# A change to a kernel

A Trainium2 kernel in raw Bass. Each change is traced through the code before it is run; then its result is given, and at the end why.

## The inputs

From the reference program:

~~~python
kernel_name = 'mk_xattn_ffn_d4_seqx_r8_31d0da'
~~~

The reference program's inputs, by name, type and shape:

~~~text
x: float32 [128, 64, 128]
ctx_768: float32 [128, 64, 96]
L0_xattn_Wq: float32 [128, 1024]
L0_xattn_Wk: float32 [96, 1024]
L0_xattn_Wv: float32 [96, 1024]
L0_xattn_Wo: float32 [1024, 128]
L0_xattn_bo: float32 [128]
L0_ffn_shared_w1: float32 [256, 128]
L0_ffn_shared_w2: float32 [128, 256]
L0_ffn_expert_w1: float32 [8, 256, 128]
L0_ffn_expert_w2: float32 [8, 128, 256]
L0_ffn_router_w: float32 [8, 128]
L0_ffn_ln_gamma: float32 [128]
L0_ffn_ln_beta: float32 [128]
L1_xattn_Wq: float32 [128, 128]
L1_xattn_bq: float32 [128]
L1_xattn_Wk: float32 [96, 128]
L1_xattn_bk: float32 [128]
L1_xattn_Wv: float32 [96, 128]
L1_xattn_bv: float32 [128]
L1_xattn_Wo: float32 [128, 128]
L1_xattn_bo: float32 [128]
L1_ffn_w1: float32 [128, 512]
L1_ffn_b1: float32 [512]
L1_ffn_w2: float32 [512, 128]
L1_ffn_b2: float32 [128]
L2_xattn_Wq: float32 [128, 1024]
L2_xattn_Wk: float32 [96, 1024]
L2_xattn_Wv: float32 [96, 1024]
L2_xattn_Wo: float32 [1024, 128]
L2_xattn_bo: float32 [128]
L2_ffn_m1: float32 [128, 64]
L2_ffn_m2: float32 [64, 8, 64]
L2_ffn_mb: float32 [8, 64]
L2_ffn_w1: float32 [128, 8, 64]
L2_ffn_w2: float32 [64, 8, 128]
L2_ffn_b2: float32 [128]
L3_xattn_w_q: float32 [128, 1024]
L3_xattn_w_k: float32 [96, 1024]
L3_xattn_w_v: float32 [96, 1024]
L3_xattn_w_out: float32 [1024, 128]
L3_xattn_b_out: float32 [128]
L3_ffn_gate_w: float32 [8, 128]
L3_ffn_experts_gate_up: float32 [8, 352, 128]
L3_ffn_experts_down: float32 [8, 128, 176]
L3_ffn_shared_gate_w: float32 [352, 128]
L3_ffn_shared_up_w: float32 [352, 128]
L3_ffn_shared_down_w: float32 [128, 352]
L3_ffn_shared_expert_gate_w: float32 [1, 128]
~~~

## The kernel

This version passes the check below. Parts that the changes do not touch are left out, as marked.

~~~python
from contextlib import ExitStack
import numpy as np
import concourse.bass as bass
from concourse import mybir
F32 = mybir.dt.float32
F32R = mybir.dt.float32r
ALU = mybir.AluOpType
ACT = mybir.ActivationFunctionType
AX = mybir.AxisListType
P = 128
D = 128
CTX = 96
# ... lines 13 to 38 left out
        self.psum = ctx.enter_context(nc.psum_tensor("bank", [P, 8, 512], F32))
        self.bank = [self.psum[:, i, :] for i in range(8)]
        self.ahead = Ahead(self, ctx)
class Ahead:
    def __init__(self, c, ctx):
# ... lines 44 to 67 left out
        def cols(n, rows=P):
            taken_cols[0] += n
            return second[0:rows, taken_cols[0] - n:taken_cols[0]]
        self.narrow = {n: cols(w, rows) for n, w, rows in (
# ... lines 72 to 105 left out
    def quantise(self, dve):
# ... lines 107 to 119 left out
        for m, rows in ((0, 18), (1, 9)):
            width = 18 * P // rows
            W, Q = (a.rearrange("p a b -> p (a b)").rearrange("p (r w) -> p r w", r=rows)
                    for a in (self.natural[m], self.quant[m]))
            s, r = self.scales[:, m, 0:rows], self.inverse[:, 0:rows]
            bc = (lambda rows, width: lambda a: a.unsqueeze(2).to_broadcast([P, rows, width]))(rows, width)
            def small(W=W, s=s, r=r, width=width):
                link(vector.tensor_reduce(s, W, axis=AX.X, op=ALU.add, apply_absolute_value=True))
                dve.wait_ge(self.quantised, count[0])
                link(vector.tensor_scalar(s, s, 1.0 / width, 1e-5, ALU.mult, ALU.max))
                dve.wait_ge(self.quantised, count[0])
                return vector.reciprocal(r, s)
            steps += [
                linked(m, small),
                linked(None, lambda W=W, Q=Q, r=r, bc=bc: vector.tensor_tensor(Q, W, bc(r), ALU.mult)),
                linked(None, lambda Q=Q: vector.tensor_scalar(Q, Q, 12582912.0, 12582912.0, ALU.add, ALU.subtract)),
                linked(None, lambda Q=Q: vector.tensor_scalar(Q, Q, -1.0, 1.0, ALU.max, ALU.min)),
            ]
            if m == 1:
                steps += [
                    linked(None, lambda Q=Q, s=s, bc=bc: vector.tensor_tensor(Q, Q, bc(s), ALU.mult)),
                    linked(None, lambda Q=Q, W=W: vector.tensor_tensor(Q, Q, W, ALU.subtract)),
# ... lines 142 to 158 left out
def normalise_group(nc, dve, c, j, xh_ready, xt_done):
    dve.wait_ge(xt_done, j)
    for t in range(j % NG * G, j % NG * G + G):
        last = nc.vector.tensor_scalar(c.xh[:, t % G, :], c.x[:, t, :], c.stats[:, t, 0:1], c.rstd[:, t:t + 1],
                                       ALU.subtract, ALU.mult)
    last.then_inc(xh_ready, 1)
def scale_group(nc, c, j, xh_ready):
    for t in range(j % NG * G, j % NG * G + G):
        last = nc.scalar.activation(c.xh[:, t % G, :], c.x[:, t, :], ACT.Identity, scale=c.rstd[:, t:t + 1],
# ... lines 168 to 172 left out
        last = nc.tensor.transpose(bank[:, t * P:(t + 1) * P], c.xh[:, t, :], c.ident[:, :])
    last.then_inc(xt_done, 1)
def keep_transposed(nc, act, c, bank, j, slot, xt_done, xT_ready, affine=None):
# ... lines 176 to 178 left out
    else:
        nc.scalar.activation(c.xT[slot][:, :], bank[:, :], ACT.Identity, scale=affine[:, 0:1], bias=affine[:, 1:2])\
            .then_inc(xT_ready, 1)
def split_transposed(nc, dve, c, j, slot, xT_ready, xT_split):
# ... lines 183 to 185 left out
    nc.vector.tensor_tensor(c.xT_lo[slot][:, :], c.xT[slot][:, :], c.xT_hi[slot][:, :].bitcast(F32), ALU.subtract)\
# ... lines 187 to 193 left out
def split_for_next(nc, dve, c, xT_ready, split_done):
# ... lines 195 to 197 left out
    nc.vector.tensor_tensor(c.xT_lo[0][:, :], c.xT[0][:, :], c.xT_hi[0][:, :].bitcast(F32), ALU.subtract)\
# ... lines 199 to 215 left out
        last = nc.vector.bn_stats(c.bn[:, t, :], c.x[:, i * G + t, :])
# ... lines 217 to 220 left out
        last = nc.vector.bn_aggr(c.group_stats[:, t, :], c.bn[:, t, :])
# ... lines 222 to 224 left out
class TokenScales:
    def __init__(self, c, tag, sb, sem, tiles=(0, NT), twice=False):
        self.c, self.twice, self.tiles = c, twice, slice(*tiles)
# ... lines 228 to 234 left out
    def steps(self, dve):
# ... lines 236 to 245 left out
        def refine(n):
            dve.wait_ge(self.root_ready, n + 1)
            link(vector.reciprocal(r, root))
            link(vector.tensor_tensor(newton, r, r, ALU.mult))
            link(vector.tensor_tensor(newton, newton, var, ALU.mult))
            link(vector.tensor_scalar(newton, newton, -0.5, 1.5, ALU.mult, ALU.add))
            link(vector.tensor_tensor(r, r, newton, ALU.mult))
        def middle():
            refine(0)
            link(vector.tensor_copy(self.first[:, :], r))
            link(vector.tensor_tensor(newton, r, r, ALU.mult))
            link(vector.tensor_tensor(newton, newton, variance, ALU.mult))
            vector.tensor_scalar(var, newton, EPS, None, ALU.add).then_inc(self.sums_ready, 1)
        def end():
            refine(int(self.twice))
            if self.twice:
                link(vector.tensor_tensor(r, r, self.first[:, :], ALU.mult))
            vector.scalar_tensor_tensor(out=c.offset[:, self.tiles], in0=c.stats[:, self.tiles, 0], scalar=-1.0, in1=r,
                                        op0=ALU.mult, op1=ALU.mult).then_inc(self.ready, 1)
# ... lines 265 to 272 left out
def split_context(nc, pool, c, ct, ct_hi, ct_lo, j, slot, turn, ct_in, ct_split):
    pool.wait_ge(ct_in[slot], 16 * (turn + 1))
    nc.gpsimd.tensor_tensor(ct_hi[slot][:, :], ct[slot][:, :], c.one[0:CTX, :].to_broadcast([CTX, GT]), ALU.mult)\
        .then_inc(ct_split, 1)
    pool.wait_ge(ct_split, 2 * j + 1)
    nc.gpsimd.tensor_tensor(ct_lo[slot][:, :], ct[slot][:, :], ct_hi[slot][:, :].bitcast(F32), ALU.subtract)\
# ... lines 279 to 285 left out
def wide_attention(c, tag, heads, dh, scale):
    nc, dram = c.nc, c.dram
    K, Q, NS = CTX, heads // 4, NG * (heads // 4)
    paired = dh == SEQ
    rows = P if paired else K
    with ExitStack() as st:
        sb, sem0 = phase(nc, st)
        sem = lambda name: sem0(f"{name}_{tag}")
        if not paired:
            wv, wo = sb(f"wv{tag}", [dh, heads, K]), sb(f"wo{tag}", [dh, heads, D])
        M1, M2, M3 = (sb(f"M{n}{tag}", [P, heads, D], F32R) for n in (1, 2, 3))
        if paired:
            wv, wo, wq, wk = c.ahead.wv, c.ahead.wo, c.ahead.wq, c.ahead.wk
            q_hi, q_lo = (sb(f"wq{n}{tag}", [D, heads * dh], F32R) for n in ("_hi", "_lo"))
            k_hi, k_lo = (sb(f"wk{n}{tag}", [K, heads * dh], F32R) for n in ("_hi", "_lo"))
        else:
            wq, wk = sb(f"wq{tag}", [dh, heads, D]), sb(f"wk{tag}", [dh, heads, K])
            A_hi, A_lo = (sb(f"A{n}{tag}", [P, heads, K], F32R) for n in ("_hi", "_lo"))
# ... lines 304 to 307 left out
        ct_lo = [sb(f"ct_lo{s}{tag}", [K, GT], F32R) for s in range(2)] if paired else None
        proj = sb(f"proj{tag}", [rows, 4, GT])
# ... lines 310 to 316 left out
        fold_bank = c.bank[0:4] if paired else (c.bank[1], c.bank[3])
# ... lines 318 to 320 left out
        folded, hi_kept, lo_kept, stack_kept = sem("folded"), sem("hi_kept"), sem("lo_kept"), sem("stack_kept")
# ... lines 322 to 345 left out
        with nc.Block() as block:
            @block.sync
            def _(sp):
                def load_x(q):
                    part = slice(q * NT // 4, (q + 1) * NT // 4)
# ... lines 351 to 377 left out
            def _(pool):
# ... lines 379 to 381 left out
                def stack_context(j, slot):
                    A, B, C = raw[slot]
                    pool.wait_ge(ct_in[slot], 48 * (j // 2 + 1))
                    def high_part(part, high):
                        nc.gpsimd.tensor_tensor(high[:, :], part[:, :], c.one[:, :].to_broadcast([P, part.shape[1]]), ALU.mult)\
                            .then_inc(ct_split, 1)
                    high_part(A, T1[slot])
                    if paired:
                        pool.wait_ge(ct_split, parts * j + 1)
                        nc.gpsimd.tensor_tensor(ct_lo[slot][:, :], A[0:K, :], T1[slot][0:K, :].bitcast(F32), ALU.subtract)\
# ... lines 392 to 394 left out
                    for n, (part, high, rows) in enumerate(((A, T1[slot], slice(96, P)), (B, T2[slot], slice(64, P)))):
                        pool.wait_ge(ct_split, parts * (j + 1) - 2 + n)
                        nc.gpsimd.tensor_tensor(high[rows, :], part[rows, :], high[rows, :].bitcast(F32), ALU.subtract)\
# ... lines 398 to 401 left out
                def multiply(n, slot):
                    pool.wait_ge(inv_ready, n + 1)
                    nc.gpsimd.tensor_tensor(segments(prob[:, slot, :]), segments(prob[:, slot, :]),
                                            per_segment(inv[:, slot, :]), ALU.mult).then_inc(prob_ready, 1)
# ... lines 406 to 418 left out
            def _(pe):
# ... lines 420 to 424 left out
                for r in range(rounds):
                    for u in range(4):
                        h = r * 4 + u
                        if not paired:
                            nc.tensor.matmul(c.bank[2 * r][:, u * K:(u + 1) * K], wq[:, h, :], wk[:, h, :],
                                             start=True, stop=True)
                        last = nc.tensor.matmul(fold_bank[r][0:K, u * D:(u + 1) * D], wv[:, h, :], wo[:, h, :],
                                                start=True, stop=True)
                    last.then_inc(folded, 1)
                if paired:
                    pe.wait_ge(lo_kept, 2)
                else:
                    pe.wait_ge(lo_kept, rounds)
                    pe.wait_ge(ident_in, 16)
                    transpose_group(nc, pe, c, xt_bank, 0, xh_ready, xt_done)
                def projection(m, i, slot, k, u, step):
                    x_parts = c.xT_hi[slot][:, :], c.xT_lo[slot][:, :]
                    ct_parts = (T1[slot][0:K, :], ct_lo[slot][:, :]) if paired else None
                    out = rot.bank(step, f"P{u}")[0:rows, :]
                    if not paired:
                        last = product(nc, out, (A_hi[:, 4 * k + u, :], A_lo[:, 4 * k + u, :]), x_parts)
                    elif u % 2 == 0:
                        cols = slice((2 * k + u // 2) * P, (2 * k + u // 2 + 1) * P)
                        last = product(nc, out, (q_hi[:, cols], q_lo[:, cols]), x_parts)
                    else:
                        cols = slice((2 * k + u // 2) * P, (2 * k + u // 2 + 1) * P)
                        last = product(nc, out, (k_hi[:, cols], k_lo[:, cols]), ct_parts)
                    last.then_inc(P_done, 1)
                def value(m, slot, k, u, step):
                    heads_of = slice(4 * k, 4 * k + 4)
                    tok = slice(u * P, (u + 1) * P)
                    for n, (tokens, weights) in enumerate(((T1, M1), (T2, M2))):
# ... lines 457 to 459 left out
                def values_rest(slot, k, step, pair):
                    for u in (2 * pair, 2 * pair + 1):
                        band = slice(32 * u, 32 * u + 32)
                        nc.tensor.matmul(rot.bank(step, f"V{u}")[:, :], T3[slot][band, :],
                                         M3[band, 4 * k:4 * k + 4, :].rearrange("p h d -> p (h d)"), start=False, stop=True,
                                         skip_group_check=True).then_inc(V_done, 1)
                def transposed_probs(n, half, prob_slot, step):
                    if half == 0:
                        pe.wait_ge(prob_ready, n + 1)
                    for u in range(4):
                        cols = slice((4 * half + u) * P, (4 * half + u + 1) * P)
# ... lines 471 to 495 left out
                def scores(m, i, slot, k):
                    for p in range(2):
                        for t in range(4):
                            for b in range(2):
                                for h in range(2):
                                    tok = slice((2 * t + b) * SEQ, (2 * t + b + 1) * SEQ)
                                    ctx = 4 * (t // 2) + 2 * b + t % 2
                                    ctx = slice(ctx * SEQ, (ctx + 1) * SEQ)
                                    out = s_bank[b * SEQ:(b + 1) * SEQ, h, (4 * p + t) * SEQ:(4 * p + t + 1) * SEQ]
                                    if paired:
                                        hr = slice(h * SEQ, (h + 1) * SEQ)
                                        last = nc.tensor.matmul(out, proj[hr, 2 * p, tok], proj[hr, 2 * p + 1, ctx],
                                                                start=True, stop=True)
                                    else:
                                        last = nc.tensor.matmul(out, proj[:, 2 * h + p, tok], raw[slot][0][0:K, ctx],
# ... lines 511 to 574 left out
            def _(act):
                if not paired:
                    first_scales.root(act)
                def keep_folded(r):
                    act.wait_ge(folded, r + 1)
                    hs = slice(r * 4, (r + 1) * 4)
                    if not paired:
                        nc.scalar.activation(A_hi[:, hs, :], c.bank[2 * r][:, 0:4 * K].rearrange("p (h k) -> p h k", h=4),
                                             ACT.Copy, scale=scale).then_inc(hi_kept, 1)
                    nc.scalar.activation(M1[0:K, hs, :], fold_bank[r][0:K, :].rearrange("p (h d) -> p h d", h=4),
                                         ACT.Copy).then_inc(hi_kept, 1)
                if paired:
                    act.wait_ge(w_in, 64)
                    nc.scalar.activation(q_hi[:, :], wq[:, :], ACT.Copy).then_inc(hi_kept, 1)
                    nc.scalar.activation(k_hi[:, :], wk[:, :], ACT.Copy).then_inc(hi_kept, 1)
                keep_folded(0)
                keep_folded(1)
                if paired:
                    keep_folded(2)
                    keep_folded(3)
                    scales.root(act)
                else:
                    keep_transposed(nc, act, c, xt_bank, 0, 0, xt_done, xT_ready)
                def keep_projection(m, u, step):
                    act.wait_ge(P_done, 4 * m + u + 1)
                    nc.scalar.activation(proj[:, u, :], rot.bank(step, f"P{u}")[0:rows, :], ACT.Copy,
                                         scale=scale if paired and u % 2 == 0 else 1.0).then_inc(P_kept, 1)
                def keep_value(m, u, step):
                    act.wait_ge(V_done, 4 * m + u + 1)
                    nc.scalar.activation(values[:, m % 3, u, :, :].rearrange("p h d -> p (h d)"),
                                         rot.bank(step, f"V{u}")[:, :], ACT.Copy).then_inc(Veven_kept, 1)
                def keep_probs(n, half, step):
                    act.wait_ge(T_done, 2 * n + half + 1)
                    nc.scalar.activation(probT[:, 4 * half:4 * half + 4, :].rearrange("p s q -> p (s q)"),
                                         rot.bank(step, f"T{half}")[:, :], ACT.Copy).then_inc(T_kept, 1)
                def exponentials(n, prob_slot):
                    act.wait_ge(S_read, n + 2)
                    nc.scalar.activation(prob[:, prob_slot, :], prob[:, prob_slot, :], ACT.Exp).then_inc(exp_done, 1)
                def group(i, slot):
                    for k in range(Q):
                        m, step = i * Q + k, slot * Q + k
                        older = k >= 2 or started(i, 1)
                        keep_projection(m, 0, step)
                        keep_projection(m, 1, step)
                        if older:
                            keep_probs(m - 2, 0, step)
                        if k or started(i, 1):
                            exponentials(m - 1, (step - 1) % 2)
                        if older:
                            keep_probs(m - 2, 1, step)
                        keep_projection(m, 2, step)
                        if k == Q - 1:
                            affine = c.ahead.affine if tag == "L0" and i == NG - 1 else None
                            if affine is not None:
                                act.wait_ge(c.ahead.small_in, 64)
                            keep_transposed(nc, act, c, xt_bank, i + 1, 1 - slot, xt_done, xT_ready, affine)
                        keep_projection(m, 3, step)
                        keep_value(m, 0, step)
                        keep_value(m, 2, step)
                        if not paired and m == 4:
                            scales.root(act)
                        if m == next_at + 1:
                            next_scales.root(act)
                        if m == next_at + 3 and next_scales.twice:
                            next_scales.root(act, 1)
                straight(group)
                for n in (NS - 2, NS - 1):
                    if n == NS - 1:
                        exponentials(NS - 1, 1)
                    for half in range(2):
                        keep_probs(n, half, (n + 2) % (2 * Q))
            @block.vector
            def _(dve):
                def stats_of_loaded(first, end):
                    for i in range(first, end):
                        if i % 4 == 0:
                            dve.wait_ge(x_in[i // 4], 16)
                        take_stats(nc, dve, c, i, ld_bn_done, ld_stats_done)
                    nc.vector.memset(c.spacer[:, :], 0.0).then_inc(loaded_stats, 1)
                    dve.wait_ge(loaded_stats, (end - 1) // 3)
                if not paired:
                    stats_of_loaded(0, 4)
                    for scale_step in first_scales.steps(dve):
# ... lines 658 to 683 stand in the diff
                        .then_inc(lo_kept, 1)
# ... lines 685 to 697 stand in the diff
                    nc.vector.tensor_reduce(neg_max[:, prob_slot, :], segments(s_bank.rearrange("p h c -> p (h c)")),
                                            axis=AX.X, op=ALU.max, negate=True).then_inc(max_ready, 1)
                    dve.wait_ge(max_ready, n + 1)
                    nc.vector.tensor_tensor(segments(prob[:, prob_slot, :]), segments(s_bank.rearrange("p h c -> p (h c)")),
                                            per_segment(neg_max[:, prob_slot, :]), ALU.add).then_inc(S_read, 1)
                def totals(n, prob_slot):
                    dve.wait_ge(exp_done, n + 1)
                    nc.vector.tensor_reduce(total[:, prob_slot, :], segments(prob[:, prob_slot, :]), axis=AX.X,
                                            op=ALU.add).then_inc(total_ready, 1)
                    dve.wait_ge(total_ready, n + 1)
                    nc.vector.reciprocal(inv[:, prob_slot, :], total[:, prob_slot, :]).then_inc(inv_ready, 1)
                def keep_value(m, u, step):
                    dve.wait_ge(V_done, 4 * m + u + 1)
                    nc.vector.tensor_copy(values[:, m % 3, u, :, :].rearrange("p h d -> p (h d)"),
                                          rot.bank(step, f"V{u}")[:, :]).then_inc(Vodd_kept, 1)
                def add_output(i):
                    dve.wait_ge(O_done, (i + 1) * Q)
                    xg = c.x[:, bass.ts(i, G), :].rearrange("p (u t) d -> p t u d", u=2)
                    nc.vector.tensor_tensor(xg, o_bank[:, :, 0:2 * D].rearrange("p t (u d) -> p t u d", u=2), xg, ALU.add)\
                        .then_inc(out_read, 1)
                def finish(i):
                    xg = c.x[:, bass.ts(i, G), :]
                    dve.wait_ge(out_read, i + 2)
                    nc.vector.tensor_tensor(xg, xg, bo[:, :].unsqueeze(1).to_broadcast([P, G, D]), ALU.add)\
                        .then_inc(x_done, 1)
                    dve.wait_ge(x_done, i + 1)
                    take_stats(nc, dve, c, i, bn_done, stats_done)
                next_steps = next_scales.steps(dve)
                aside = c.ahead.quantise(dve) if tag == "L0" else []
                def group(i, slot):
                    for k in range(Q):
                        m, step = i * Q + k, slot * Q + k
                        if k or started(i, 1):
                            maxima(m - 1, (step - 1) % 2)
                        if paired and i == 0 and k in (1, 2):
                            keep_rest(k + 1)
                        if not paired and m < 4:
                            stats_of_loaded(4 + 3 * m, 7 + 3 * m)
                        if not paired and m in (3, 5):
                            scale_steps.pop(0)()
                        if m >= next_at and (m - next_at) % 2 == 0 and next_steps:
                            next_steps.pop(0)()
                        if i >= 2 and aside:
                            aside.pop(0)()
                        if k == Q - 2:
                            normalise_group(nc, dve, c, i + 1, xh_ready, xt_done)
                        if Q > 2 and k == 2 and started(i, 1):
                            finish(i - 1)
                        if Q == 2 and k == 0 and started(i, 2):
                            finish(i - 2)
                        if k or started(i, 1):
                            totals(m - 1, (step - 1) % 2)
                        keep_value(m, 1, step)
                        if k == Q - 1:
                            split_transposed(nc, dve, c, i + 1, 1 - slot, xT_ready, xT_split)
                        keep_value(m, 3, step)
                        if k == 1 and started(i, 1):
                            add_output(i - 1)
                straight(group)
                maxima(NS - 1, 1)
                totals(NS - 1, 1)
                if Q == 2:
                    finish(NG - 2)
                else:
                    normalise_group(nc, dve, c, NG + 1, xh_ready, xt_done)
                add_output(NG - 1)
                finish(NG - 1)
def narrow_attention(c, tag, heads, dh, scale):
    nc, dram = c.nc, c.dram
    K, Q, R, W = CTX, 4, 4, dh + 1
    NS = NG * Q
    with ExitStack() as st:
        sb, sem0 = phase(nc, st)
        sem = lambda name: sem0(f"{name}_{tag}")
        wq, wk, wv, wo, bq, bk, bv, bo, band_mask = (c.ahead.narrow[n] for n in ("wq", "wk", "wv", "wo", "bq", "bk", "bv", "bo",
                                                                                 "mask"))
        wq_hi, wq_lo = sb("nwq_hi", [D, P], F32R), sb("nwq_lo", [D, P], F32R)
        wk_hi, wk_lo = sb("nwk_hi", [K, P], F32R), sb("nwk_lo", [K, P], F32R)
        bo_all = sb("nbo_all", [P, D])
        ct = [sb(f"nct{s}", [K, GT]) for s in range(2)]
        ct_hi, ct_lo = ([sb(f"nct{n}{s}", [K, GT], F32R) for s in range(2)] for n in ("_hi", "_lo"))
# ... lines 779 to 814 left out
        with nc.Block() as block:
# ... lines 816 to 822 left out
            def _(pool):
                nc.gpsimd.memset(values[:, :, :, :, :], 1.0).then_inc(ones_set, 1)
                split_context(nc, pool, c, ct, ct_hi, ct_lo, 0, 0, 0, ct_in, ct_split)
                def split_tokens(j, slot):
                    pool.wait_ge(xT_ready, j + 1)
                    nc.gpsimd.tensor_tensor(c.xT_hi[slot][:, :], c.xT[slot][:, :], c.one[:, :].to_broadcast([P, GT]),
                                            ALU.mult).then_inc(xT_split, 1)
                    pool.wait_ge(xT_split, 2 * j + 1)
                    nc.gpsimd.tensor_tensor(c.xT_lo[slot][:, :], c.xT[slot][:, :], c.xT_hi[slot][:, :].bitcast(F32),
                                            ALU.subtract).then_inc(xT_split, 1)
                def mask_queries(j, slot):
                    pool.wait_ge(q_kept, j + 1)
                    for k in range(Q):
                        nc.gpsimd.tensor_tensor(qm[:, slot, k, :], qT[:, :], band_mask[:, k:k + 1].to_broadcast([P, GT]),
                                                ALU.mult).then_inc(qm_ready, 1)
# ... lines 838 to 858 left out
            def _(pe):
# ... lines 860 to 878 left out
                def scores(k, slot):
                    for j in range(2):
                        for t in range(G):
                            for b in range(2):
                                tok = slice((2 * t + b) * SEQ, (2 * t + b + 1) * SEQ)
                                ctx = 4 * (t // 2) + 2 * b + t % 2
                                ctx = slice(ctx * SEQ, (ctx + 1) * SEQ)
                                for r in range(2):
                                    band = slice((2 * (k // 2) + r) * 32, (2 * (k // 2) + r + 1) * 32)
# ... lines 888 to 1064 left out
            def _(dve):
# ... lines 1066 to 1068 left out
                for n, (w, hi, lo) in enumerate(((wq, wq_hi, wq_lo), (wk, wk_hi, wk_lo))):
                    nc.vector.tensor_copy(hi[:, :], w[:, :]).then_inc(w_split, 1)
                    dve.wait_ge(w_split, 2 * n + 1)
                    nc.vector.tensor_tensor(lo[:, :], w[:, :], hi[:, :].bitcast(F32), ALU.subtract)\
# ... lines 1073 to 1085 left out
                def normalise_output(j):
# ... lines 1087 to 1090 left out
                    nc.vector.tensor_tensor(out_n[:, :, :].rearrange("p t (g d) -> p t g d", d=dh), o[:, :, :, 0:dh],
                                            inv[:, :, :].unsqueeze(3).to_broadcast([P, 2, 2 * heads, dh]), ALU.mult)\
# ... lines 1093 to 1124 left out
        self.engine, self.sem, self.base, self.per, self.n = engine, sem, i * per, per, 0
# ... lines 1126 to 1131 left out
class Experts:
    def __init__(self, c, tag, E, F, gated, paired, router_width, chain_length, norm_twice=False):
        self.norm_twice = norm_twice
        self.c, self.tag, self.E, self.F, self.gated, self.paired = c, tag, E, F, gated, paired
# ... lines 1136 to 1141 left out
    def run(self, load_weights, prepare_dve, prepare_pe, prepare_act, route, weights, weights_at, affine, row_scale):
# ... lines 1143 to 1170 left out
        with nc.Block() as block:
# ... lines 1172 to 1238 left out
            def _(act):
                prepare_act(act)
                def group(i, slot, first):
                    for n in range(C):
# ... lines 1243 to 1246 left out
                        else:
                            nc.scalar.activation(h[:, n % NH, :], gate_bank(n, slot)[0:F, :], ACT.Silu,
                                                 scale=row_scale[:, n:n + 1]).then_inc(h_ready, 1)
                        if n == 2:
                            act.wait_ge(shifted_ready, i + 1)
                            last = nc.scalar.activation(e[:, :, 0:8], shifted[:, :, :], ACT.Exp)
                            if R > 8:
                                last = nc.scalar.activation(e[:, :, 8:R], logits[:, :, 8:R], ACT.Exp, scale=-1.0)
# ... lines 1255 to 1264 left out
            def _(dve):
# ... lines 1266 to 1268 left out
                def add(i, slot, ex):
# ... lines 1270 to 1273 left out
                    nc.vector.tensor_tensor(out, y_bank[ex % NY][:, :].rearrange("p (t d) -> p t d", t=G),
                                            self.gates[:, slot, :, ex:ex + 1].to_broadcast([P, G, D]), ALU.mult)\
# ... lines 1276 to 1283 left out
                def group(i, slot, first):
# ... lines 1285 to 1290 left out
                    nc.vector.tensor_tensor(shifted[:, :, :], logits[:, :, 0:8],
                                            self.top[:, :].unsqueeze(2).to_broadcast([P, G, 8]), ALU.subtract)\
                        .then_inc(shifted_ready, 1)
                    routing = route(nc, ch, e, slot)
                    for n in range(C):
# ... lines 1296 to 1300 left out
                        if gated:
                            dve.wait_ge(silu_done, i * C + n + 3)
                            nc.vector.tensor_tensor(h[:, n % NH, :], up_bank[n % NB][0:F, :], silu[:, n % NB, :],
                                                    ALU.mult).then_inc(h_ready, 1)
# ... lines 1305 to 1325 left out
def first_of_largest(nc, ch, values, order, largest, eq, key_max):
    def bc(a):
        return a[:, :].unsqueeze(2).to_broadcast([P, G, 8])
    return [
        lambda: ch.link(nc.vector.reduce_max(largest[:, :], values[:, :, 0:8], AX.X)),
        lambda: ch.link(nc.vector.tensor_tensor(eq[:, :, :], values[:, :, 0:8], bc(largest), ALU.is_equal)),
        lambda: ch.link(nc.vector.tensor_tensor(eq[:, :, :], eq[:, :, :],
                                                order[:, :].unsqueeze(1).to_broadcast([P, G, 8]), ALU.mult)),
# ... lines 1334 to 1336 left out
def softmax8(nc, ch, e, probs, total):
    return [
        lambda: ch.link(nc.vector.reduce_sum(total[:, :], e[:, :, 0:8], AX.X)),
        lambda: ch.link(nc.vector.reciprocal(total[:, :], total[:, :])),
        lambda: ch.link(nc.vector.tensor_tensor(probs[:, :, :], e[:, :, 0:8],
                                                total[:, :].unsqueeze(2).to_broadcast([P, G, 8]), ALU.mult)),
    ]
def ternary_moe(c):
# ... lines 1345 to 1347 left out
    with ExitStack() as st:
# ... lines 1349 to 1384 left out
        def route(nc, ch, e, slot):
            return softmax8(nc, ch, e, probs, total) + first_of_largest(nc, ch, probs, order, largest, eq, key_max) + [
                lambda: ch.link(nc.vector.tensor_tensor(x.gates[:, slot, :, 1:9], eq[:, :, :],
                                                        largest[:, :].unsqueeze(2).to_broadcast([P, G, 8]), ALU.mult)),
            ]
        x.run(lambda sp: None, prepare_dve, prepare_pe, prepare_act, route, (W1, None, None, None, W2, WR), {}, affine, c.ahead.scales[:, 0, :])
def gated_moe(c):
    nc, dram = c.nc, c.dram
    C, F, R, LAG, SLOTS = 14, 126, 9, 4, 5
    with ExitStack() as st:
# ... lines 1395 to 1405 left out
        hi = [sb(f"{n}_hi_M3", [rows, C, cols], F32R) for n, rows, cols in shapes]
        lo = [sb(f"{n}_lo_M3", [rows, C, cols], F32R) for n, rows, cols in shapes]
# ... lines 1408 to 1414 left out
        gate_bank, up_bank, g_bank, yT_bank, bank = c.bank[0:2], c.bank[2:4], c.bank[4:6], c.bank[6], c.bank[7]
        hi_kept, lo_kept, down_kept, owner_kept, gates_zero = (
            sem(n) for n in ("hi_kept", "lo_kept", "down_kept", "owner_kept", "gates_zero"))
# ... lines 1418 to 1425 left out
        scales = TokenScales(c, "M3", sb, sem)
        pieces = [slice(0, 5), slice(5, 10), slice(10, 14)]
# ... lines 1428 to 1431 left out
        with nc.Block() as block:
            @block.sync
            def _(sp):
                for q in range(8):
                    s = slice(q * NT // 8, (q + 1) * NT // 8)
# ... lines 1437 to 1440 left out
            def _(pool):
                nc.gpsimd.memset(gates[:, :, :], 0.0).then_inc(gates_zero, 1)
                pool.wait_ge(c.ahead.experts_in, 64)
                nc.gpsimd.tensor_tensor(owner[:, :, :].rearrange("p n f -> p (n f)"),
                                        c.ahead.owner.rearrange("p n f -> p (n f)"),
                                        c.one[0:CTX, :].to_broadcast([CTX, C * F]), ALU.mult).then_inc(owner_kept, 1)
                def split_hi(j, slot):
                    pool.wait_ge(xT_ready, j + 1)
                    nc.gpsimd.tensor_tensor(c.xT_hi[slot][:, :], c.xT[slot][:, :], c.one[:, :].to_broadcast([P, GT]), ALU.mult)\
                        .then_inc(xT_split, 1)
                def split_lo(j, slot):
                    pool.wait_ge(xT_split, 2 * j + 1)
                    nc.gpsimd.tensor_tensor(c.xT_lo[slot][:, :], c.xT[slot][:, :], c.xT_hi[slot][:, :].bitcast(F32),
                                            ALU.subtract).then_inc(xT_split, 1)
                def low_part(a):
                    pool.wait_ge(hi_ready, a + 1)
                    nc.gpsimd.tensor_tensor(h_lo[:, a % SLOTS, :], h[:, a % 3, :], h_hi[:, a % SLOTS, :].bitcast(F32),
                                            ALU.subtract).then_inc(lo_ready, 1)
                for k, part in enumerate(pieces):
                    pool.wait_ge(hi_kept, hi_order.index((2, k)) + 1)
                    nc.gpsimd.tensor_tensor(lo[2][:, part, :], raw[2][:, part, :], hi[2][:, part, :].bitcast(F32),
                                            ALU.subtract).then_inc(down_kept, 1)
# ... lines 1463 to 1470 left out
            def _(pe):
# ... lines 1472 to 1482 left out
                def gate_up(i, n):
# ... lines 1484 to 1486 left out
                    if i == 0 and n % 5 == 0:
                        pe.wait_ge(lo_kept, split_wait(1, n)[1])
# ... lines 1489 to 1553 left out
            def _(act):
                def keep_hi(first, end):
                    for m, k in hi_order[first:end]:
                        nc.scalar.activation(hi[m][:, pieces[k], :], raw[m][:, pieces[k], :], ACT.Copy).then_inc(hi_kept, 1)
                def exponents(j):
                    act.wait_ge(shifted_ready, j + 1)
                    nc.scalar.activation(e[:, :, 0:8], shifted[:, :, :], ACT.Exp)
                    nc.scalar.activation(e[:, :, 8:R], logits[:, :, 8:R], ACT.Exp, scale=-1.0).then_inc(e_ready, 1)
# ... lines 1562 to 1571 left out
                def scale_tile(j, s):
                    n = j * G + s
                    last = nc.scalar.activation(c.xh[:, s, :], c.x[:, n, :], ACT.Identity, scale=c.rstd[:, n:n + 1],
# ... lines 1575 to 1615 left out
            def _(dve):
                def keep_lo(first, end):
                    for k in range(first, end):
                        m, part = lo_order[k][0], pieces[lo_order[k][1]]
                        dve.wait_ge(hi_kept, hi_order.index(lo_order[k]) + 1)
                        nc.vector.tensor_tensor(lo[m][:, part, :], raw[m][:, part, :], hi[m][:, part, :].bitcast(F32),
                                                ALU.subtract).then_inc(lo_kept, 1)
                def shift_logits(j):
# ... lines 1624 to 1629 left out
                    nc.vector.tensor_tensor(shifted[:, :, :], logits[:, :, 0:8],
                                            top[:, :].unsqueeze(2).to_broadcast([P, G, 8]), ALU.subtract)\
                        .then_inc(shifted_ready, 1)
                    return ch
                def route(j, ch):
# ... lines 1635 to 1637 left out
                    ] + softmax8(nc, ch, e, probs, total) + first_of_largest(
                        nc, ch, probs, order, largest, eq, key_max) + [
                        lambda: ch.link(nc.vector.scalar_tensor_tensor(out=rest[:, :, :], in0=eq[:, :, :], scalar=-2.0,
                                                                       in1=probs[:, :, :], op0=ALU.mult, op1=ALU.add)),
                    ] + first_of_largest(nc, ch, rest, order, largest, eq2, key_max) + [
                        lambda: ch.link(nc.vector.tensor_tensor(eq[:, :, :], eq[:, :, :], eq2[:, :, :], ALU.add)),
                        lambda: ch.link(nc.vector.tensor_tensor(gates[:, :, 1:9], eq[:, :, :], probs[:, :, :], ALU.mult)),
# ... lines 1645 to 1647 left out
                def gates_rest(j):
                    dve.wait_ge(gT_hi_kept, j + 1)
                    nc.vector.tensor_tensor(gT[j % 2][32:41, :], bank[32:41, :], gT[j % 2][32:41, :].bitcast(F32),
                                            ALU.subtract).then_inc(gT_ready, 1)
# ... lines 1652 to 1667 left out
                for i in range(NG):
                    for n in range(C):
# ... lines 1670 to 1672 left out
                        nc.vector.tensor_tensor(t[:, a % 2, :], up_bank[a % 2][0:F, :], silu[:, a % 2, :], ALU.mult)\
# ... lines 1674 to 1696 left out
                        nc.vector.tensor_tensor(h[:, a % 3, :], t[:, a % 2, :], g_bank[a % 2][0:F, :], ALU.mult)\
# ... lines 1698 to 1701 left out
def piecewise_ffn(c):
    nc, dram = c.nc, c.dram
    N, LAG = 4, 3
    with ExitStack() as st:
# ... lines 1706 to 1713 left out
        y, y_grid = sb("py", [P, G, D]), sb("py_grid", [P, G, D])
# ... lines 1715 to 1728 left out
        with nc.Block() as block:
            @block.gpsimd
            def _(pool):
# ... lines 1732 to 1734 left out
                for i in range(NG):
                    for n in range(N):
                        pool.wait_ge(knots, i * N + n + 3)
                        nc.gpsimd.tensor_tensor(G1[:, n, :], G0[:, n, :], G1[:, n, :], ALU.subtract)\
# ... lines 1739 to 1791 left out
            def _(act):
                nc.scalar.activation(four[:, :], c.ident[:, :], ACT.Copy, scale=4.0).then_inc(four_set, 1)
# ... lines 1794 to 1846 left out
            def _(dve):
# ... lines 1848 to 1855 left out
                def distance(i, n):
                    dve.wait_ge(X_ready, i * N + n + 1)
                    nc.vector.scalar_tensor_tensor(out=rest[:, n, :], in0=X[:, n % 2, :], scalar=QUARTER - GRID,
                                                   in1=u[:, n % 2, :], op0=ALU.subtract, op1=ALU.subtract)\
                        .then_inc(rest_ready, 1)
                def weighted(i, n):
                    dve.wait_ge(rest_ready, i * N + n + 1)
                    dve.wait_ge(diff_ready, i * N + n + 1)
                    nc.vector.tensor_tensor(part[:, n, :], rest[:, n, :], G1[:, n, :], ALU.mult).then_inc(part_ready, 1)
                def rounded(i, n):
                    dve.wait_ge(y_done, i * N + n + N + 1)
                    dve.wait_ge(O_done, i * N + n + 1)
                    nc.vector.tensor_scalar(h[:, n, :], y_bank[n % 2][:, :], GRID, GRID, ALU.add, ALU.subtract)\
# ... lines 1869 to 1875 left out
                def add_output(i):
                    dve.wait_ge(y_rounded, i + 1)
                    xg = c.x[:, bass.ts(i, G), :]
                    nc.vector.scalar_tensor_tensor(out=xg, in0=y_grid[:, :, :], scalar=GRID, in1=xg, op0=ALU.subtract,
# ... lines 1880 to 1908 left out
def masked_ffn(c):
    nc, dram = c.nc, c.dram
    DL, F, PARTS = 64, 512, 8
    with ExitStack() as st:
# ... lines 1913 to 1915 left out
        R = 97
        m2A, m2B = sb("m2A", [P, F], F32R), sb("m2B", [R, F], F32R)
        ones = sb("kones", [R, GT])
        triangle, earlier = c.ahead.before64, sb("earlier", [P, P], F32R)
# ... lines 1920 to 1942 left out
        with nc.Block() as block:
# ... lines 1944 to 1947 left out
            def _(pool):
                nc.gpsimd.memset(ones[DL:R, :], 1.0).then_inc(ones_set, 1)
                def choose(i, t):
# ... lines 1951 to 1954 left out
                    nc.gpsimd.tensor_tensor(chosenT[:, t % 2, :], first_mark[:, t % 2, :], relu[:, t % 2, :], ALU.mult)\
# ... lines 1956 to 1960 left out
            def _(pe):
# ... lines 1962 to 1975 left out
                def logits(i, t, slot):
# ... lines 1977 to 1980 left out
                    tok = slice(t * P, (t + 1) * P)
# ... lines 1982 to 2082 left out
            def _(dve):
# ... lines 2084 to 2086 left out
                def low_of_rank(i, slot):
                    dve.wait_ge(lr_high, 2 * i + 1)
                    nc.vector.tensor_tensor(lrA[slot][DL:P, :], lr_bank[DL:P, :], lrA[slot][DL:P, :].bitcast(F32), ALU.subtract)\
                        .then_inc(lr_ready, 1)
                dve.wait_ge(m2_high, 1)
                nc.vector.tensor_tensor(m2B[0:DL, :], m2[0:DL, :], m2A[0:DL, :].bitcast(F32), ALU.subtract)
                nc.vector.tensor_tensor(m2B[96:R, :], m2mb[96:R, :], m2B[96:R, :].bitcast(F32), ALU.subtract)\
# ... lines 2094 to 2108 left out
                def keep_first(i, t):
                    dve.wait_ge(count_done, i * G + t + 1)
                    dve.wait_ge(chosen_ready, i * G + t + 1)
                    nc.vector.scalar_tensor_tensor(out=first_mark[:, t % 2, :], in0=count_bank[:, :], scalar=0.0,
                                                   in1=eqT[:, t % 2, :].bitcast(F32), op0=ALU.is_equal, op1=ALU.mult)\
# ... lines 2114 to 2147 left out
def store_stream(c):
    nc = c.nc
    with ExitStack() as st:
        _, sem = phase(nc, st)
        stored = sem("stored")
        with nc.Block() as block:
            @block.sync
            def _(sp):
                for q in range(4):
                    s = slice(q * NT // 4, (q + 1) * NT // 4)
                    sp.dma_start(c.dram["out"][:, s, :], c.x[:, s, :]).then_inc(stored, 16)
                sp.wait_ge(stored, 64)
ATTENTIONS = {
    "L0": dict(heads=8, dh=128, scale=128.0 ** -0.5),
    "L1": dict(heads=16, dh=8, scale=8.0 ** -0.5),
    "L2": dict(heads=16, dh=64, scale=64.0 ** -0.5),
    "L3": dict(heads=16, dh=64, scale=64.0 ** -0.5),
}
FFNS = {"L0": ternary_moe, "L1": piecewise_ffn, "L2": masked_ffn, "L3": gated_moe}
def build(nc, dram, only=None):
# ... lines 2168 to 2174 left out
        if only not in (None, "fL3"):
            store_stream(c)
def lay_out(inp):
# ... lines 2178 to 2187 left out
    for layer, cfg in ATTENTIONS.items():
# ... lines 2189 to 2191 left out
        if layer == "L1":
# ... lines 2193 to 2195 left out
            o["L1mask"] = np.tile(np.repeat(np.eye(4, dtype=np.float32) * np.float32(cfg["scale"]), dh, axis=0), (4, 1))
# ... lines 2197 to 2222 left out
    def chunks(shared, routed):
        rows = np.concatenate([shared, routed.reshape(-1, D)])
        return np.pad(rows, ((0, 4), (0, 0))).reshape(14, 126, D)
# ... lines 2226 to 2245 left out
~~~

## The check

Each version is built for the chip and then run in the instruction-level simulator with its race detector on. The run must end, and the outputs must be finite and agree with the reference within bounds. A version can fail by a data race, a semaphore race, a deadlock, NaN or inf, wrong values, a read of memory that it has not written, or a refusal by the build. The simulator fills memory that was never written with NaN and refuses most reads of bytes that still belong to an earlier tile.

## Change 1, to the kernel above

~~~diff
--- before.py
+++ after.py
@@ -658,26 +658,31 @@
                         scale_step()
                     normalise_group(nc, dve, c, 0, xh_ready, xt_done)
                 scale_steps = scales.steps(dve)
-                def keep_rest(r):
+                def keep_low_queries(r):
                     hs = slice(r * 4, (r + 1) * 4)
-                    if not paired:
-                        dve.wait_ge(hi_kept, 2 * r + 1)
-                        nc.vector.scalar_tensor_tensor(out=A_lo[:, hs, :].rearrange("p h k -> p (h k)"),
-                                                       in0=c.bank[2 * r][:, 0:4 * K], scalar=scale,
-                                                       in1=A_hi[:, hs, :].bitcast(F32).rearrange("p h k -> p (h k)"),
-                                                       op0=ALU.mult, op1=ALU.subtract).then_inc(lo_kept, 1)
-                    dve.wait_ge(hi_kept, r + 3 if paired else 2 * r + 2)
-                    def flat(M, rows):
-                        return M[rows, hs, :].rearrange("p h d -> p (h d)")
+                    dve.wait_ge(hi_kept, 2 * r + 1)
+                    nc.vector.scalar_tensor_tensor(out=A_lo[:, hs, :].rearrange("p h k -> p (h k)"),
+                                                   in0=c.bank[2 * r][:, 0:4 * K], scalar=scale,
+                                                   in1=A_hi[:, hs, :].bitcast(F32).rearrange("p h k -> p (h k)"),
+                                                   op0=ALU.mult, op1=ALU.subtract).then_inc(lo_kept, 1)
+                def flat(M, rows, r):
+                    return M[rows, r * 4:(r + 1) * 4, :].rearrange("p h d -> p (h d)")
+                def stack_copies(r):
+                    dve.wait_ge(folded, r + 1)
                     for M, to, rows in ((M1, slice(96, P), slice(0, 32)), (M2, slice(64, 96), slice(32, 64)),
                                         (M2, slice(96, P), slice(64, 96))):
-                        nc.vector.tensor_copy(flat(M, to), fold_bank[r][rows, :])
-                    nc.vector.tensor_tensor(flat(M2, slice(0, 64)), fold_bank[r][0:64, :],
-                                            flat(M1, slice(0, 64)).bitcast(F32), ALU.subtract)
+                        nc.vector.tensor_copy(flat(M, to, r), fold_bank[r][rows, :])
+                def stack_differences(r):
+                    dve.wait_ge(hi_kept, r + 3 if paired else 2 * r + 2)
+                    nc.vector.tensor_tensor(flat(M2, slice(0, 64), r), fold_bank[r][0:64, :],
+                                            flat(M1, slice(0, 64), r).bitcast(F32), ALU.subtract)
                     for u in range(4):
-                        last = nc.vector.tensor_tensor(flat(M3, slice(32 * u, 32 * u + 32)), fold_bank[r][64:96, :],
-                                                       flat(M1, slice(64, 96)).bitcast(F32), ALU.subtract)
+                        last = nc.vector.tensor_tensor(flat(M3, slice(32 * u, 32 * u + 32), r), fold_bank[r][64:96, :],
+                                                       flat(M1, slice(64, 96), r).bitcast(F32), ALU.subtract)
                     last.then_inc(stack_kept, 1)
+                def keep_rest(r):
+                    stack_copies(r)
+                    stack_differences(r)
                 if paired:
                     dve.wait_ge(hi_kept, 1)
                     nc.vector.tensor_tensor(q_lo[:, :], wq[:, :], q_hi[:, :].bitcast(F32), ALU.subtract)\
@@ -685,13 +690,17 @@
                     dve.wait_ge(hi_kept, 2)
                     nc.vector.tensor_tensor(k_lo[:, :], wk[:, :], k_hi[:, :].bitcast(F32), ALU.subtract)\
                         .then_inc(lo_kept, 1)
-                keep_rest(0)
-                keep_rest(1)
-                if paired:
+                    keep_rest(0)
+                    keep_rest(1)
                     for scale_step in scale_steps:
                         scale_step()
                 else:
+                    keep_low_queries(0)
+                    keep_low_queries(1)
+                    stack_copies(0)
                     split_transposed(nc, dve, c, 0, 0, xT_ready, xT_split)
+                    stack_differences(0)
+                    keep_rest(1)
                 dve.wait_ge(bo_in, 16)
                 def maxima(n, prob_slot):
                     dve.wait_ge(S_done, n + 1)
~~~

### Trace

1. The diff, hunk by hunk.
- Hunk 1a: the `A_lo` part of `keep_rest` becomes `keep_low_queries(r)`. It touches `hi_kept`, `lo_kept`, `c.bank[2 * r]`, `A_hi` and `A_lo`.
- Hunk 1b: `flat` gains an argument `r`.
- Hunk 1c: the three copies from `fold_bank[r]` into `M1[96:128]`, `M2[64:96]` and `M2[96:128]` become `stack_copies(r)`. They now stand behind `dve.wait_ge(folded, r + 1)`.
- Hunk 1d: the subtractions become `stack_differences(r)`, behind the old `hi_kept` wait, and still increment `stack_kept`.
- Hunk 2: the paired path calls `keep_rest(0)` and `keep_rest(1)` as before. The unpaired path runs `keep_low_queries(0)`, `keep_low_queries(1)`, `stack_copies(0)`, `split_transposed`, `stack_differences(0)`, `keep_rest(1)`.

2. Which layers take which path. `paired = dh == SEQ`, and the definition of `SEQ` is left out. The paired scores slice `proj[hr, ...]` with `hr = slice(h * SEQ, (h + 1) * SEQ)` for h = 0, 1 over `rows = P`, which fits SEQ = 64. L0 (heads 8, dh 128) is then unpaired, with `fold_bank = (c.bank[1], c.bank[3])`. L2 and L3 (heads 16, dh 64) are paired, with `fold_bank = c.bank[0:4]`. The dispatch in `build` is left out. The printed code names the tag `"L0"` inside `wide_attention`, so the unpaired path runs.

3. The `hi_kept` counts on ScalarE.
- Unpaired, `keep_folded(0)`: the `A_hi` copy from bank 0 gives 1, and the `M1[0:K]` copy from bank 1 gives 2.
- Unpaired, `keep_folded(1)`: `A_hi` from bank 2 gives 3, and `M1` from bank 3 gives 4.
- Paired: `q_hi` gives 1, `k_hi` gives 2, and `keep_folded(r)` gives r + 3 from bank r.

These match the old wait `r + 3 if paired else 2 * r + 2`. That wait meant that ScalarE had finished reading `fold_bank[r]`, and the old code placed it ahead of the three copies.

4. `keep_low_queries` and `lo_kept`. For r = 0 it waits for `hi_kept` ≥ 1 and reads bank 0 and `A_hi[:, 0:4]`. For r = 1 it waits for ≥ 3 and reads bank 2 and `A_hi[:, 4:8]`. Each wait follows ScalarE's read of the same bank and its write of `A_hi`. `lo_kept` still reaches 2, which meets `pe.wait_ge(lo_kept, rounds)` with two rounds. Both instructions are correctly guarded.

5. Unpaired `stack_copies(0)`. Does its read of bank 1 overlap ScalarE's read of bank 1? VectorE has already passed `hi_kept` ≥ 3 in `keep_low_queries(1)`. All increments of `hi_kept` come from ScalarE, whose queue the Trainium skill ("PSUM — Partial Sum Buffer") calls strict FIFO. The value 3 therefore includes increment 2, the bank 1 copy, so this read is ordered. `folded` ≥ 1 covers the matmul writes.

6. Unpaired `keep_rest(1)`. `stack_copies(1)` reads bank 3 after `folded` ≥ 2 only, while ScalarE's read of bank 3 is increment 4. Two earlier VectorE waits could cover it.
- `stack_differences(0)` waits for `hi_kept` ≥ 2, which is too low.
- `split_transposed` takes `xT_ready`, which ScalarE increments in `keep_transposed`, issued after `keep_folded(1)`. The wait lines of `split_transposed` are left out, so the cover cannot be confirmed from the printed lines.

This suspicion stays open and probably closes.

7. TensorE's release in the unpaired path. In the old order `lo_kept` = 2 came after `keep_rest(0)` had issued its reads of bank 1. Now `lo_kept` = 2 comes before every VectorE read of banks 1 and 3. After `pe.wait_ge(lo_kept, rounds)`, TensorE runs `transpose_group` into `xt_bank` and then projections into `rot.bank(...)`. The old code already read bank 3 after `lo_kept` = 2, so `xt_bank` is not bank 3 unless another guard exists. Whether it is bank 1 depends on lines that are left out. `stack_differences(0)` and `keep_rest(1)` also fall after `xT_split` now. The bank map of `rot` and TensorE's `stack_kept` waits are left out as well, so no finding is drawn here.

8. Paired `keep_rest(0)`, run by hand. VectorE waits for `hi_kept` ≥ 1 and writes `q_lo`, then waits for ≥ 2 and writes `k_lo`. `stack_copies(0)` waits for `folded` ≥ 1 and reads `fold_bank[0][0:32]`, `[32:64]` and `[64:96]`, all 512 columns of bank 0. On ScalarE, `keep_folded(0)` runs `act.wait_ge(folded, r + 1)`, the same count of 1, and then reads `fold_bank[r][0:K, :]`, partitions 0 to 95 of bank 0. That read is increment 3 of `hi_kept`. VectorE has observed only 2, and ScalarE has waited on nothing from VectorE. Both engines are released by the same increment and read quadrants 0, 1 and 2 of bank 0 with no order between them.

9. Is a read against a read a fault? The Trainium skill ("PSUM — Partial Sum Buffer") states that two different engines on one bank × quadrant at once raise `PSUM_COLLISION`. It includes a ScalarE read against a VectorE read, and it says colliding readers mostly get wrong data. Different quadrants would be clean, but each of the three copies lies inside ScalarE's 0:96 range. The wait that closed this case, `dve.wait_ge(hi_kept, r + 3 ...)`, now sits after the copies. This is an unordered PSUM bank conflict.

10. The later paired trips.
- r = 1: `stack_differences(0)` has waited for ≥ 3. `stack_copies(1)` reads bank 1 after `folded` ≥ 2, while ScalarE's read of bank 1 is increment 4. The same conflict recurs.
- r = 2 and r = 3: these run inside `group` at k = 1 and 2, after `maxima` waits on `S_done`. The scores depend on `proj`, which ScalarE writes after all four `keep_folded` calls. The connecting TensorE waits are left out, so these two are probably ordered.

11. SBUF side of the early copies. VectorE writes `M1[96:128, hs]` while ScalarE writes `M1[0:96, hs]`, which are disjoint partitions. `M2[64:128]` is written by the copies and `M2[0:64]` by the subtraction. `stack_differences` reads `M1[0:64]` and `M1[64:96]` after the `hi_kept` wait, so ScalarE's write precedes that read. `flat(M, rows, r)` gives 4 × 128 = 512 columns, as the old `hs` slice did. Operands, engines and dtypes are unchanged, and no space is added.

12. Deadlock and semaphore counts. `folded` depends on TensorE's fold loop, which precedes its `lo_kept` wait. In the unpaired path, `split_transposed` needs the transpose. The transpose needs `lo_kept` = 2 and `xh_ready`, and VectorE issues both earlier. `stack_kept` is still incremented once per r, in the order 0, 1. If TensorE waited on `stack_kept` before that transpose there would be a cycle, but the printed lines show no such wait. `folded` has one incrementing engine, so the new waits are unambiguous.

13. Weighing. The build should accept the code, since the instructions are the old ones. The possible L0 hazards of steps 6 and 7 rest on lines that are left out and would be races as well. The fault shown by the printed lines is in steps 8 to 10: in the paired layers, VectorE's `tensor_copy` from `fold_bank[0]` and `fold_bank[1]` and ScalarE's `activation` from the same bank and quadrants have no ordering on any schedule. The remaining doubt is whether the race detector counts two reads of one bank as a conflict. The forecast is a data race in the form of a PSUM bank conflict, at the latest at `stack_copies(0)` of the first paired layer.

Verdict before the run: it fails with a data race (chance of passing: 17 in 100).

### Result

The version failed with a data race.

~~~text
PsumBankConflict: PSUM bank conflict (core 0): Activation READ(bank) and the earlier DVE READ(bank) both use PSUM bank 0, partitions 0-31, and nothing orders them: the earlier instruction is DVE instruction #2259 and engine Activation is only synchronized with DVE instructions through #2256.
Prior Instruction I-29449 : DVE TensorCopy wait:S[folded_L2]>=1 out=[dt.float32r@M1L2_set+196608:[[2048, 32], [1, 512]]] in=[dt.float32@bank_set:[[4096, 32], [1, 512]]] 
Current Instruction I-28247 : ACT Activation wait:S[folded_L2]>=1 out=[dt.float32r@M1L2_set:[[2048, 96], [1, 512]]] in=[dt.float32@bank_set:[[4096, 96], [1, 512]], 0, 1, 0] func=ActivationFunctionType.Copy  update:S[hi_kept_L2]++1
~~~

## Trying a fix

Step 8 found this fault. DVE #2259 is the first `tensor_copy` of paired `stack_copies(0)` in L2. It and ScalarE's `M1` copy both wait only for `folded_L2` ≥ 1 and read bank 0, partitions 0-31. The copies need the `hi_kept` wait ahead of them, for every r.

~~~diff
--- before.py
+++ after.py
@@ -669,10 +669,9 @@
                     return M[rows, r * 4:(r + 1) * 4, :].rearrange("p h d -> p (h d)")
                 def stack_copies(r):
-                    dve.wait_ge(folded, r + 1)
+                    dve.wait_ge(hi_kept, r + 3 if paired else 2 * r + 2)
                     for M, to, rows in ((M1, slice(96, P), slice(0, 32)), (M2, slice(64, 96), slice(32, 64)),
                                         (M2, slice(96, P), slice(64, 96))):
                         nc.vector.tensor_copy(flat(M, to, r), fold_bank[r][rows, :])
                 def stack_differences(r):
-                    dve.wait_ge(hi_kept, r + 3 if paired else 2 * r + 2)
                     nc.vector.tensor_tensor(flat(M2, slice(0, 64), r), fold_bank[r][0:64, :],
                                             flat(M1, slice(0, 64), r).bitcast(F32), ALU.subtract)
~~~

Each copy now follows ScalarE's read of the same bank, and `stack_differences(r)` always follows `stack_copies(r)`, so its operands stay covered. The paired order equals the old one. The unpaired order of the change stays, and `stack_copies(0)` asks for 2 where 3 was already seen. No count changes and no cycle arises, since ScalarE needs no VectorE work before those increments. The remaining risk is a left-out TensorE wait or bank use in L0. Chance of passing: 92 in 100.

The patched version passed the check.

The run confirms that no bank conflict is left in the simulator; the patched version was not run on a chip. The patch cures the fault and gives up the copies' start on `folded` alone. "for every r" is too wide: unpaired `stack_copies(0)` already stood behind `hi_kept` ≥ 3. "ScalarE needs no VectorE work" likely fails for L0, where `first_scales.root(act)` precedes `keep_folded(0)`. VectorE runs the `first_scales` steps ahead of the copies, so that need closes no cycle. A wait in `keep_rest`, ahead of `stack_copies(r)`, would also do.

## Why change 1 failed

The rule comes from the Trainium skill ("PSUM — Partial Sum Buffer"): two engines must not use one bank × quadrant at once, reads against reads included. Before the change, `dve.wait_ge(hi_kept, r + 3 if paired else 2 * r + 2)` stood ahead of these copies.

A chip would be harmed whenever the two reads overlap in time: that page reports `PSUM_COLLISION`, status 1004 and mostly wrong read data (not run here).

The trace in hindsight. Steps 8 and 9 decided it and hold.

The result settles the doubt of step 13: the detector counts two reads of one bank. The second conflict of step 10 (bank 1, increment 4) was not reported; the patched version removes it by waiting for `hi_kept` ≥ 4.

Step 2 inferred `SEQ`, and step 4 inferred two rounds. Steps 6, 7, 12 and the r = 2, 3 case of step 10 rested on left-out lines. The patched version keeps the order of steps 7 and 12, so neither fails in the simulator. L0 likely ran before L2 without a report, which suggests that step 6 closes.

To carry over. When a ScalarE or VectorE read of PSUM is moved from a wait on the other reader's semaphore to a wait on the producing matmul's semaphore, list every engine that reads or writes that bank × quadrant on each branch. Check that the waits still order the moved read against each access by another engine.
